# A change to a kernel

A Trainium2 kernel in Tile for eight cores. Each change is traced through the code before it is run; then its result is given, and at the end why.

## The inputs

From the reference program:

~~~python
kernel_name = 'mk_prb_d1_jaxref_r8_5d4ddb'
_drawn_inputs = setup_float32
def setup_float32(seed: int=0):
    np.random.seed(seed)
    _w = jnp.asarray
    def _L0_attn_setup():
        import jax, jax.numpy as jnp
        import numpy as np
        B, S, D = (2, 256, 128)
        H, DH = (16, 64)
        SCALE = DH ** (-0.5)
        key = jax.random.key(0)
        ks = jax.random.split(key, 5)
        def w(k, shape):
            return jax.random.normal(k, shape, dtype=jnp.float32) * 0.02
        return {'x': jax.random.normal(ks[0], (B, S, D), dtype=jnp.float32), 'Wq': w(ks[1], (D, H * DH)), 'Wk': w(ks[2], (D, H * DH)), 'Wv': w(ks[3], (D, H * DH)), 'Wo': w(ks[4], (H * DH, D)), 'bo': jnp.zeros((D,), dtype=jnp.float32)}
    _L0_attn_in = _L0_attn_setup()
    def _L0_ffn_setup():
        import jax, jax.numpy as jnp
        import numpy as np
        B, T, D, E = (4, 128, 128, 8)
        HD = 4 * D
        key = jax.random.key(0)
        k1, k2, k3, k4 = jax.random.split(key, 4)
        std = 0.5 * D ** (-0.5)
        bound = 3.0 ** 0.5 * std
        x = jax.random.normal(k1, (B, T, D), dtype=jnp.float32)
        router_w = jax.random.normal(k2, (E, D), dtype=jnp.float32) * 0.02
        expert_fc = jax.random.uniform(k3, (E, D, HD), dtype=jnp.float32, minval=-bound, maxval=bound)
        expert_proj = jax.random.normal(k4, (E, D, HD), dtype=jnp.float32) * 0.02
        return {'x': x, 'router_w': router_w, 'expert_fc': expert_fc, 'expert_proj': expert_proj}
    _L0_ffn_in = _L0_ffn_setup()
    _d = {'L0_attn_x': _L0_attn_in['x'], 'L0_attn_Wq': _L0_attn_in['Wq'], 'L0_attn_Wk': _L0_attn_in['Wk'], 'L0_attn_Wv': _L0_attn_in['Wv'], 'L0_attn_Wo': _L0_attn_in['Wo'], 'L0_attn_bo': _L0_attn_in['bo'], 'L0_ffn_router_w': _L0_ffn_in['router_w'], 'L0_ffn_expert_fc': _L0_ffn_in['expert_fc'], 'L0_ffn_expert_proj': _L0_ffn_in['expert_proj']}
    _x0 = _d['L0_attn_x']
    _d['L0_attn_x'] = jax.random.normal(jax.random.fold_in(jax.random.key(0), 1), (1, 2048, 128), dtype=_x0.dtype)
    del _x0
    return _d
def setup_float32(seed=0):
    import zlib
    import numpy as np
    out = dict(_drawn_inputs(seed))
    spreads = {'L0_attn_bo': (0.0, 0.316)}
    factors = {'L0_attn_Wq': 8.0, 'L0_attn_Wk': 8.0, 'L0_attn_Wv': 8.0, 'L0_attn_Wo': 8.0}
    for name, (base, spread) in spreads.items():
        noise = np.random.default_rng([zlib.crc32(name.encode()), seed]).standard_normal(out[name].shape)
        drawn = base * np.exp(spread * noise) if base else spread * noise
        out[name] = jnp.asarray(drawn.astype(out[name].dtype))
    for name, factor in factors.items():
        out[name] = (out[name] * factor).astype(out[name].dtype)
    return out
def setup_inputs():
    return {k: jnp.asarray(v).astype(jnp.bfloat16) for k, v in setup_float32(0).items()}
~~~

## The kernel

This version passes the check below.

~~~python
from contextlib import ExitStack
import concourse.bass as bass
from concourse import mybir
from concourse.masks import make_identity
BF = mybir.dt.bfloat16
F32 = mybir.dt.float32
ALU = mybir.AluOpType
ACTF = mybir.ActivationFunctionType
AX = mybir.AxisListType
ENG = mybir.EngineType
CORES = ("core_a", "core_b", "hbm")
GROUP = [list(range(8))]
LIMIT = 64.0
def input_shard_spec():
    return {
        "L0_attn_x": (None, CORES, None),
        "L0_attn_Wq": (None, CORES),
        "L0_attn_Wk": (None, CORES),
        "L0_attn_Wv": (None, CORES),
        "L0_ffn_expert_proj": (CORES, None, None),
    }
def sync_dep(tc, later, earlier, why):
    tc.add_manual_dep(later.ins, earlier.ins.name,
                      mybir.DependencyInfo(mybir.DependencyClass.Sync, mybir.DependencyReason.DATA), reason=why)
def kernel(tc, ins, outs):
    nc = tc.nc
    out = outs[0]
    x, wq, wk, wv = (ins["L0_attn_" + n] for n in ("x", "Wq", "Wk", "Wv"))
    wo, bo = ins["L0_attn_Wo"], ins["L0_attn_bo"]
    rw, fc, proj = (ins["L0_ffn_" + n] for n in ("router_w", "expert_fc", "expert_proj"))
    with tc.sbuf_pool(name="const", bufs=1) as cp, tc.sbuf_pool(name="work", bufs=2) as wp, \
            tc.sbuf_pool(name="pp", bufs=9) as pp, \
            tc.psum_pool(name="ps", bufs=2) as ps, tc.psum_pool(name="pb", bufs=2) as pb, tc.psum_pool(name="pa", bufs=1) as pa, \
            tc.manual_schedule(engines={ENG.PE, ENG.Activation, ENG.DVE, ENG.SP, ENG.Pool}), ExitStack() as stack:
        def C(shape, dt, name):
            return cp.tile(shape, dt, name=name)
        def S():
            return ps.tile([128, 2, 512], F32, name="S", tag="S")
        def B(dt=F32):
            return pb.tile([128, 512 if dt == F32 else 1024], dt, name="B", tag="B")
        exchange = []
        def post(key, last, dst, src, **pattern):
            cc, sems, shared = exchange[-1]
            if key not in shared:
                shared[key] = [next(sems), 0, []]
            entry = shared[key]
            entry[1] += cc.remote_dma_broadcast_einops(dst, src, remote_sem=entry[0], **pattern)
            entry[2].append(dst)
            if last:
                cc.wait_inc(entry[0], entry[1], acquire=entry[2])
        def gather(key, dst, src, last=True):
            post(key, last, dst, src, repeat="R p f -> S p R f")
        def alltoall(key, dst, src, last=True):
            post(key, last, dst, src, rearrange="R p S f -> S p R f")
        xt = [C([128, 128], BF, f"xt{t}") for t in range(2)]
        wk_s, wq_s, wv_s = C([128, 128], BF, "wk_s"), C([128, 128], BF, "wq_s"), C([128, 128], BF, "wv_s")
        nc.sync.dma_start(out=xt[0][:], in_=x[0, 0:128])
        nc.gpsimd.dma_start(out=wk_s[:], in_=wk[:, :])
        nc.sync.dma_start(out=xt[1][:], in_=x[0, 128:256])
        nc.sync.dma_start(out=wq_s[:], in_=wq[:, :])
        nc.sync.dma_start(out=wv_s[:], in_=wv[:, :])
        rw_s = C([8, 128], BF, "rw_s")
        nc.sync.dma_start(out=rw_s[:], in_=rw[:, :])
        pj_s = C([128, 512], BF, "pj_s")
        nc.sync.dma_start(out=pj_s[:], in_=proj[0])
        eps = C([128, 1], F32, "eps")
        nc.vector.memset(eps[:], 1e-5)
        warm = wp.tile([128, 1], F32, name="warm")
        nc.scalar.activation(warm[:], eps[:], ACTF.Sqrt)
        acc = [pa.tile([128, 512], F32, name=f"acc{i}") for i in range(2)]
        zero = C([128, 512], BF, "zero")
        nc.vector.memset(zero[:], 0.0)
        def spin(n, w=512):
            for _ in range(n):
                nc.tensor.matmul(acc[1][:, 0:w], lhsT=zero[:, 0:128], rhs=zero[:, 0:w], start=True, stop=True)
        spin(6)
        ident = C([128, 128], BF, "ident")
        make_identity(nc, ident[:])
        ones = C([128, 128], BF, "ones")
        nc.gpsimd.memset(ones[:], 1.0)
        iota8 = C([128, 8], F32, "iota8")
        nc.gpsimd.iota(iota8[:], pattern=[[1, 8]], base=0, channel_multiplier=0,
                       allow_small_or_imprecise_dtypes=True)
        v1 = C([128, 16, 2, 65], BF, "v1")
        nc.gpsimd.memset(v1[:, :, :, 64:65], 1.0)
        xall = [C([128, 8, 32 * nb], BF, f"xall{g}") for g, nb in enumerate((1, 3, 4))]
        pjt = C([128, 8, 512], BF, "pjt")
        kT = C([128, 2048], BF, "kT")
        qT = C([128, 8, 256], BF, "qT")
        otr = [C([128, 8, 128], BF, f"otr{t}") for t in range(2)]
        yall = [C([128, 8, 128], BF, f"yall{t}") for t in range(2)]
        accf = C([128, 2, 128], F32, "accf")
        og = [C([128, 8, 128], BF, f"og{u}") for u in range(2)]
        rest = C([128, 2, 8, 32], BF, "rest")
        ksq, qsq = C([128, 2048], BF, "ksq"), C([128, 2048], BF, "qsq")
        big = C([128, 4], BF, "big")
        y7 = [C([128, 128], BF, f"y7{u}") for u in range(2)]
        bigs = C([128, 8, 4], BF, "bigs")
        heads = C([128, 2], BF, "heads")
        unsafe = C([1, 1], mybir.dt.int32, "unsafe")
        mask = C([128, 2, 8], F32, "mask")
        xown = C([128, 2, 128], BF, "xown")
        shared = xall + [pjt, otr[0], otr[1], yall[0], yall[1], og[0], og[1], rest, bigs]
        cc = stack.enter_context(tc.collective(replica_groups=GROUP, shared_outs=[t[:] for t in shared], sems=13))
        exchange.append((cc, iter(cc.sems), {}))
        mvs, sds, xtp, evac = [], [], [], []
        raw = ps.tile([128, 2, 1024], BF, name="raw", tag="S")
        for t in range(2):
            nc.tensor.transpose(raw[:, 0, t * 128:(t + 1) * 128], xt[t][:], ident[:])
        for t in range(2):
            st = wp.tile([128, 6], F32, name="st")
            mv = C([128, 2], F32, f"mv{t}")
            nc.vector.bn_stats(out=st[:], in_=xt[t][:])
            nc.vector.bn_aggr(out=mv[:], in_=st[:])
            sd = wp.tile([128, 1], F32, name="sd")
            nc.scalar.activation(sd[:], mv[:, 1:2], ACTF.Sqrt, bias=eps[:])
            sds.append(sd)
            mvs.append(mv)
        for t in range(2):
            rstd = wp.tile([128, 1], F32, name="rstd")
            nc.vector.reciprocal(rstd[:], sds[t][:])
            xn = wp.tile([128, 128], BF, name="xn")
            nc.vector.tensor_scalar(out=xn[:], in0=xt[t][:], scalar1=mvs[t][:, 0:1], scalar2=rstd[:],
                                    op0=ALU.subtract, op1=ALU.mult)
            xtp.append(B(BF))
            nc.tensor.transpose(xtp[t][:, 0:128], xn[:], ident[:])
        evac.append(nc.vector.tensor_copy(xown[:, 0], xtp[0][:, 0:128]))
        nc.tensor.transpose(raw[:, 0, 256:264], rw_s[:], ident[0:8, 0:8])
        evac.append(nc.vector.tensor_copy(xown[:, 1], xtp[1][:, 0:128]))
        nc.scalar.activation(warm[:], eps[:], ACTF.Exp)
        xraw = C([128, 264], BF, "xraw")
        nc.vector.tensor_copy(xraw[:], raw[:, 0, 0:264])
        bo_b = C([128, 128], BF, "bo_b")
        wo_s = C([128, 8, 128], BF, "wo_s")
        fc_s = [C([128, 2, 512], BF, f"fc_s{i}") for i in range(4)]
        late = [nc.sync.dma_start(out=fc_s[i][:], in_=fc[2 * i:2 * i + 2].rearrange("e d h -> d e h")) for i in range(4)]
        late.append(nc.sync.dma_start(out=bo_b[:], in_=bo[:].unsqueeze(0).broadcast_to([128, 128])))
        late.append(nc.sync.dma_start(out=wo_s[:], in_=wo.rearrange("(r p) d -> p r d", p=128)))
        for d in late:
            sync_dep(tc, d, evac[1], "the exchange of the tokens goes first on the DMA engines")
        for c in range(4):
            nc.tensor.matmul(acc[0][:, c * 128:(c + 1) * 128], lhsT=pj_s[:, c * 128:(c + 1) * 128], rhs=ident[:],
                             start=(c == 0), stop=True, skip_group_check=True)
        pjo = C([128, 512], BF, "pjo")
        nc.scalar.copy(pjo[:], acc[0][:])
        gather("x0", xall[0][:], xown[:, 0, 0:32])
        gather("x1", xall[1][:], xown[:, 0, 32:128])
        gather("x2", xall[2][:], xown[:, 1])
        gather("pj", pjt[:], pjo[:])
        nc.gpsimd.memset(heads[:], 0.0)
        nc.gpsimd.memset(heads[0:64, 0:1], 1.0)
        nc.gpsimd.memset(heads[64:128, 1:2], 1.0)
        lgs = C([128, 3, 8], F32, "lgs")
        def routing_mm():
            lg = B()
            for t in range(3):
                nc.tensor.matmul(lg[:, t * 8:t * 8 + 8], lhsT=xraw[:, t * 128:(t + 1) * 128] if t < 2 else ones[:],
                                 rhs=xraw[:, 256:264], start=(t == 0), stop=True, skip_group_check=True)
            nc.vector.tensor_copy(lgs[:].rearrange("p t e -> p (t e)"), lg[:, 0:24])
        mx8 = C([128, 2, 8], F32, "mx8")
        ix8 = C([128, 2, 8], mybir.dt.uint32, "ix8")
        ixf = C([128, 2], F32, "ixf")
        off = C([128, 2, 8], F32, "off")
        def routing_mean():
            for t in range(2):
                nc.gpsimd.tensor_scalar(out=off[:, t], in0=lgs[:, 2], scalar1=mvs[t][:, 0:1], scalar2=None, op0=ALU.mult)
            nc.gpsimd.tensor_tensor(lgs[:, 0:2], lgs[:, 0:2], off[:], op=ALU.subtract)
        def routing():
            for t in range(2):
                nc.vector.max(out=mx8[:, t], in_=lgs[:, t])
                nc.vector.max_index(out=ix8[:, t], in_max=mx8[:, t], in_values=lgs[:, t])
        def masks():
            nc.gpsimd.tensor_copy(ixf[:], ix8[:, :, 0])
            for t in range(2):
                nc.gpsimd.tensor_scalar(out=mask[:, t], in0=iota8[:], scalar1=ixf[:, t:t + 1], scalar2=None,
                                        op0=ALU.is_equal)
        def residual_start():
            for t in range(2):
                nc.gpsimd.tensor_tensor(accf[:, t], xt[t][:], bo_b[:], op=ALU.add)
        def square(dst, src):
            nc.gpsimd.tensor_tensor(dst, src, src, op=ALU.mult)
        def block(b):
            g, i = (0, 0) if b < 1 else (1, b - 1) if b < 4 else (2, b - 4)
            return xall[g][:, :, 32 * i:32 * i + 32]
        def keys(k, nk):
            g, i = (0, k) if k < 2 else (1, k - 2) if k < 8 else (2, k - 8)
            return xall[g][:].rearrange("p r f -> p (r f)")[:, i * 128:(i + nk) * 128]
        def q_mm(dst, j):
            nc.tensor.matmul(dst, lhsT=wq_s[:], rhs=block(j),
                             start=True, stop=True, skip_group_check=True)
        def q_one(j):
            s = B()
            q_mm(s[:, 0:256], j)
            nc.vector.tensor_copy(qT[:, j], s[:, 0:256])
        def q_two(j):
            s = B()
            q_mm(s[:, 0:256], j)
            q_mm(s[:, 256:512], j + 1)
            nc.vector.tensor_copy(qT[:, j:j + 2].rearrange("p j q -> p (j q)"), s[:])
        def k_mm(dst, k0, nk):
            nc.tensor.matmul(dst, lhsT=wk_s[:], rhs=keys(k0, nk), start=True, stop=True, skip_group_check=True)
        def k_copy(src, k0, nk):
            nc.vector.tensor_copy(kT[:, k0 * 128:(k0 + nk) * 128], src)
        def k_four(s, k0):
            k_mm(s[:], k0, 4)
            k_copy(s[:], k0, 4)
        def v_four(s, k0):
            for i in range(4):
                k = k0 + i
                nc.tensor.matmul(s[:, i * 128:(i + 1) * 128], lhsT=keys(k, 1), rhs=wv_s[:],
                                 start=(i == 0), stop=True, skip_group_check=True)
            nc.vector.tensor_copy(v1[:, k0:k0 + 4, :, 0:64], s[:].rearrange("p (k h d) -> p k h d", k=4, h=2))
        sS, pS, accs = {}, {}, {}
        def QK(n):
            j, kk = n // 8, n % 8
            s = sS[n] = S()
            ni, q0, nq = (2, 0, 256) if j < 7 else (4, 128 * (kk // 4), 128)
            for i in range(ni):
                k = (kk * 2 + i) if j < 7 else (kk % 4) * 4 + i
                for h in range(2):
                    hs = slice(64 * h, 64 * h + 64)
                    nc.tensor.matmul(s[:, h, i * nq:(i + 1) * nq], lhsT=kT[hs, k * 128:(k + 1) * 128],
                                     rhs=qT[hs, j, q0:q0 + nq], start=(i == 0), stop=True, skip_group_check=True)
        def EXP(n):
            p = pS[n] = pp.tile([128, 2, 512], BF, name="p")
            nc.scalar.activation(p[:], sS.pop(n)[:], ACTF.Exp, scale=0.125)
        def PV(n):
            j, kk = n // 8, n % 8
            p = pS.pop(n)
            if j == 7:
                for i in range(4):
                    k = (kk % 4) * 4 + i
                    for h in range(2):
                        nc.tensor.matmul(acc[kk // 4][:, h * 65:h * 65 + 65], lhsT=p[:, h, i * 128:(i + 1) * 128],
                                         rhs=v1[:, k, h, :], start=(k == 0 and h == 0), stop=(k == 15),
                                         skip_group_check=True)
                return
            for i in range(2):
                k = kk * 2 + i
                for h in range(2):
                    for u in range(2):
                        c = (h * 2 + u) * 65
                        for rb in range(2):
                            rs = slice(64 * rb, 64 * rb + 64)
                            nc.tensor.matmul(acc[rb][:, c:c + 65],
                                             lhsT=p[rs, h, i * 256 + u * 128:i * 256 + (u + 1) * 128],
                                             rhs=v1[rs, k, h, :],
                                             start=(k == 0 and h == 0 and u == 0), stop=(k == 15),
                                             skip_group_check=True)
        ons = {}
        def normalise(j):
            on = ons[j] = wp.tile([128, 2, 2, 64], BF, name="on")
            rl = wp.tile([128, 4, 1], F32, name="rl")
            half = wp.tile([128, 260], F32, name="half")
            nc.vector.tensor_copy(half[:], acc[0][:, 0:260])
            osum = wp.tile([128, 4, 65], F32, name="osum")
            nc.vector.tensor_tensor(osum[:].rearrange("p a b -> p (a b)"), acc[1][:, 0:260], half[:], op=ALU.add)
            nc.vector.reciprocal(rl[:], osum[:, :, 64:65])
            nc.vector.tensor_tensor(on[:].rearrange("p u h d -> p h u d"),
                                    osum[:, :, 0:64].rearrange("p (h u) d -> p h u d", h=2),
                                    rl[:].rearrange("p (h u) o -> p h u o", h=2).broadcast_to([128, 2, 2, 64]),
                                    op=ALU.mult)
        def normalise_last(u):
            on = wp.tile([128, 2, 64], BF, name="on7")
            ons[u] = on[:]
            rl = wp.tile([128, 2, 1], F32, name="rl7")
            src = acc[u][:, 0:130].rearrange("p (h d) -> p h d", d=65)
            nc.vector.reciprocal(rl[:], src[:, :, 64:65])
            nc.vector.tensor_tensor(on[:], src[:, :, 0:64], rl[:].broadcast_to([128, 2, 64]), op=ALU.mult)
        def send_last(u):
            s = B()
            nc.tensor.matmul(s[:, 0:128], lhsT=ons.pop(u).rearrange("p h d -> p (h d)"), rhs=ident[:], start=True, stop=True)
            ot = wp.tile([128, 128], BF, name="ot7")
            nc.vector.tensor_copy(ot[:], s[:, 0:128])
            gather(f"og{u}", og[u][:], ot[:])
        hl = C([128, 2, 128], BF, "hl")
        def split():
            nc.vector.tensor_copy(hl[:, 0], accf[:, 1])
            nc.vector.tensor_tensor(hl[:, 1], accf[:, 1], hl[:, 0], op=ALU.subtract)
        def residual():
            s = B()
            for i in range(2):
                nc.tensor.matmul(s[:, 32 * i:32 * i + 32], lhsT=hl[:, i], rhs=ident[:, 96:128], start=(i == 0), stop=True,
                                 skip_group_check=True)
            rt = wp.tile([128, 64], BF, name="rt")
            nc.vector.tensor_copy(rt[:], s[:, 0:64])
            for i in range(2):
                gather("rest", rest[:, i], rt[:, 32 * i:32 * i + 32], last=(i == 1))
        ys = {}
        def output_last(u):
            s = ys[u] = B()
            for i in range(2):
                nc.tensor.matmul(s[:, 0:128], lhsT=rest[:, i, 4 * u:4 * u + 4].rearrange("p r f -> p (r f)"), rhs=ident[:],
                                 start=(i == 0), stop=False)
            for r in range(8):
                nc.tensor.matmul(s[:, 0:128], lhsT=og[u][:, r], rhs=wo_s[:, r], start=False, stop=(r == 7))
        def store_last(u):
            y = y7[u]
            nc.vector.tensor_copy(y[:], ys.pop(u)[:, 0:128])
            queue = nc.scalar if u == 0 else nc.sync
            queue.dma_start(out=out[0].rearrange("(r t p) d -> r t p d", t=2, p=128)[4 * u:4 * u + 4, 1, 96:128], in_=y[:])
        def norms(src, c):
            s = B()
            for i in range(16):
                nc.tensor.matmul(s[:, 2 * i:2 * i + 2], lhsT=src[:, i * 128:(i + 1) * 128], rhs=heads[:],
                                 start=(i == 0), stop=True, skip_group_check=True)
            nc.vector.tensor_reduce(out=big[:, c:c + 2], in_=s[:, 0:32].rearrange("p (i h) -> p h i", h=2), axis=AX.X, op=ALU.max)
        top = C([32, 1], BF, "top")
        def norms_max():
            s = B()
            nc.tensor.matmul(s[0:32, 0:128], lhsT=bigs[:].rearrange("p r c -> p (r c)"), rhs=ident[:], start=True, stop=True)
            nc.vector.tensor_reduce(out=top[:], in_=s[0:32, 0:128], axis=AX.X, op=ALU.max)
        def norms_flag():
            s = B()
            nc.tensor.matmul(s[0:1, 0:32], lhsT=top[:], rhs=ident[0:32, 0:32], start=True, stop=True)
            tops = wp.tile([1, 8, 4], F32, name="tops")
            nc.vector.tensor_copy(tops[:].rearrange("p r c -> p (r c)"), s[0:1, 0:32])
            nc.vector.tensor_tensor(tops[:, :, 0:2], tops[:, :, 0:2], tops[:, :, 2:4], op=ALU.mult)
            most = wp.tile([1, 1], F32, name="most")
            nc.vector.tensor_reduce(out=most[:], in_=tops[:, :, 0:2], axis=AX.XY, op=ALU.max)
            nc.vector.tensor_scalar(out=unsafe[:], in0=most[:], scalar1=float((8 * LIMIT) ** 2), scalar2=None, op0=ALU.is_gt)
        onall = C([128, 32, 64], BF, "onall")
        headf = C([128, 2], F32, "headf")
        def guarded():
            nc.vector.tensor_copy(headf[:], heads[:])
            with tc.For_i(0, 2) as h:
                mine = wp.tile([128, 1], F32, name="mine")
                nc.vector.tensor_copy(mine[:], headf[:, bass.ds(h, 1)])
                vh = wp.tile([128, 16, 64], BF, name="vh")
                nc.vector.tensor_copy(vh[:].rearrange("p k d -> p k () d"), v1[:, :, bass.ds(h, 1), 0:64])
                with tc.For_i(0, 16) as i:
                    qc = wp.tile([128, 128], BF, name="qc")
                    nc.vector.tensor_scalar(out=qc[:], in0=qT[:].rearrange("p j q -> p (j q)")[:, bass.ds(i * 128, 128)],
                                            scalar1=mine[:], scalar2=None, op0=ALU.mult)
                    ss = [S(), S()]
                    for c in range(4):
                        nc.tensor.matmul(ss[c // 2][:, c % 2], lhsT=qc[:], rhs=kT[:, c * 512:(c + 1) * 512], start=True, stop=True)
                    mx = wp.tile([128, 2], F32, name="mx")
                    for c in range(2):
                        nc.vector.tensor_reduce(out=mx[:, c:c + 1], in_=ss[c][:].rearrange("p b f -> p (b f)"), axis=AX.X, op=ALU.max)
                    nm = wp.tile([128, 1], F32, name="nm")
                    nc.vector.tensor_tensor(nm[:], mx[:, 0:1], mx[:, 1:2], op=ALU.max)
                    nc.vector.tensor_scalar_mul(nm[:], nm[:], -0.125)
                    pg = wp.tile([128, 2, 1024], BF, name="pg")
                    ls = wp.tile([128, 2], F32, name="ls")
                    for c in range(2):
                        nc.scalar.activation(pg[:, c], ss[c][:].rearrange("p b f -> p (b f)"), ACTF.Exp, bias=nm[:],
                                             scale=0.125, accum_out=ls[:, c:c + 1])
                    rg = wp.tile([128, 1], F32, name="rg")
                    nc.vector.tensor_tensor(rg[:], ls[:, 0:1], ls[:, 1:2], op=ALU.add)
                    nc.vector.reciprocal(rg[:], rg[:])
                    pt = wp.tile([128, 16, 128], BF, name="pt")
                    for c in range(2):
                        tp = B(BF)
                        for k in range(8):
                            nc.tensor.transpose(tp[:, k * 128:(k + 1) * 128], pg[:, c, k * 128:(k + 1) * 128], ident[:])
                        nc.vector.tensor_copy(pt[:, 8 * c:8 * c + 8].rearrange("p c f -> p (c f)"), tp[:])
                    for k in range(16):
                        nc.tensor.matmul(acc[0][:, 0:64], lhsT=pt[:, k], rhs=vh[:, k], start=(k == 0), stop=(k == 15))
                    nc.vector.tensor_scalar(out=onall[:, bass.ds(i * 2 + h, 1)].rearrange("p o d -> p (o d)"), in0=acc[0][:, 0:64],
                                            scalar1=rg[:], scalar2=None, op0=ALU.mult)
        hqs, hrs = {}, {}
        def expert_h(e, b):
            s = B()
            for c in range(2):
                nc.tensor.matmul(s[:, c * 256:(c + 1) * 256],
                                 lhsT=fc_s[e // 2][:, e % 2, (2 * b + c) * 128:(2 * b + c + 1) * 128],
                                 rhs=xown[:].rearrange("p t f -> p (t f)"), start=(c == 0), stop=True, skip_group_check=True)
            hr = pp.tile([128, 512], BF, name="hr", bufs=4)
            nc.vector.tensor_scalar_max(hr[:], s[:], 0.0)
            if b == 0:
                hqs[e] = wp.tile([128, 4, 256], BF, name="hq")
            nc.gpsimd.tensor_tensor(hqs[e][:, 2 * b:2 * b + 2].rearrange("p c f -> p (c f)"), hr[:], hr[:], op=ALU.mult)
        def expert_o(e):
            s = B()
            hq = hqs.pop(e)
            for t in range(2):
                for c in range(4):
                    nc.tensor.matmul(s[:, t * 128:(t + 1) * 128], lhsT=hq[:, c, t * 128:(t + 1) * 128],
                                     rhs=pjt[:, e, c * 128:(c + 1) * 128], start=(t == 0 and c == 0), stop=(c == 3),
                                     skip_group_check=True)
            for t in range(2):
                nc.vector.scalar_tensor_tensor(out=accf[:, t], in0=s[:, t * 128:(t + 1) * 128],
                                               scalar=mask[:, t, e:e + 1], in1=accf[:, t], op0=ALU.mult, op1=ALU.add)
        def send(j):
            on = ons.pop(j)
            ot = wp.tile([128, 8, 32], BF, name="ot")
            s = B()
            for u in range(2):
                nc.tensor.matmul(s[:, u * 128:(u + 1) * 128], lhsT=on[:, u].rearrange("p h d -> p (h d)"),
                                 rhs=ident[:], start=(u == 0), stop=True, skip_group_check=True)
            nc.vector.tensor_copy(ot[:].rearrange("p r f -> p (r f)"), s[:, 0:256])
            alltoall("o" + "0000112"[j], otr[j // 4][:, :, 32 * (j % 4):32 * (j % 4) + 32], ot[:], last=j in (3, 5, 6))
        def output(t, lo, hi, key, last=True):
            s = B()
            for r in range(8):
                nc.tensor.matmul(s[0:hi, 0:128], lhsT=otr[t][:, r, 0:hi], rhs=wo_s[:, r], start=(r == 0), stop=(r == 7))
            y = wp.tile([128, 128], BF, name="y")
            nc.vector.tensor_tensor(y[lo:hi], s[lo:hi, 0:128], accf[lo:hi, t], op=ALU.add)
            gather(key, yall[t][lo:hi], y[lo:hi], last=last)
        def store(t, lo, hi, queue):
            queue.dma_start(out=out[0].rearrange("(r t p) d -> t p r d", t=2, p=128)[t, lo:hi], in_=yall[t][lo:hi])
        s = B()
        s1 = B()
        k_mm(s1[:, 0:256], 0, 2)
        q_mm(s[:, 0:256], 0)
        nc.scalar.copy(qT[:, 0], s[:, 0:256])
        k_copy(s1[:, 0:256], 0, 2)
        k_mm(acc[0][:], 2, 4)
        k_mm(acc[1][:, 0:256], 6, 2)
        QK(0)
        k_copy(acc[0][:, 0:256], 2, 2)
        QK(1)
        k_copy(acc[0][:, 256:512], 4, 2)
        k_copy(acc[1][:, 0:256], 6, 2)
        events = {}
        def at(n, f, *a):
            events.setdefault(n, []).append(lambda: f(*a))
        at(0, lambda: k_four(B(), 8))
        at(1, lambda: k_four(B(), 12))
        at(2, lambda: v_four(acc[0], 0))
        at(2, lambda: v_four(acc[1], 4))
        at(3, lambda: v_four(B(), 8))
        at(3, lambda: v_four(B(), 12))
        at(5, q_one, 1)
        at(7, residual_start)
        at(7, routing_mm)
        at(7, routing_mean)
        at(12, routing)
        at(12, masks)
        for i, n in enumerate((16, 17, 18, 19)):
            at(n, lambda i=i: square(ksq[:, i * 512:(i + 1) * 512], kT[:, i * 512:(i + 1) * 512]))
        for i, n in enumerate((26, 27, 33, 49)):
            at(n, lambda i=i: square(qsq[:, i * 512:(i + 1) * 512], qT[:, 2 * i:2 * i + 2].rearrange("p j q -> p (j q)")))
        for j in range(7):
            at(8 * j + 8, normalise, j)
            at(8 * j + 11, send, j)
        at(6, q_one, 2)
        at(19, q_two, 3)
        for e, n in enumerate((9, 13, 21, 23, 29, 37, 39, 45)):
            at(n, expert_h, e, 0)
            at(n, expert_h, e, 1)
        for e, n in enumerate((15, 17, 25, 31, 33, 41, 47, 49)):
            at(n, expert_o, e)
        at(27, q_two, 5)
        at(43, q_one, 7)
        at(35, norms, ksq, 0)
        at(51, norms, qsq, 2)
        at(51, lambda: gather("big", bigs[:], big[:]))
        at(50, split)
        at(51, residual)
        at(53, output, 0, 0, 128, "y0", False)
        at(55, output, 1, 0, 64, "y0")
        at(55, store, 0, 0, 128, nc.sync)
        at(55, store, 1, 0, 64, nc.sync)
        at(55, norms_max)
        at(57, norms_flag)
        at(63, output, 1, 64, 96, "y1")
        at(63, store, 1, 64, 96, nc.sync)
        at(64, normalise_last, 1)
        at(64, output_last, 0)
        at(64, send_last, 1)
        at(64, store_last, 0)
        at(64, output_last, 1)
        at(64, store_last, 1)
        at(60, normalise_last, 0)
        at(61, send_last, 0)
        pv_at = {0: 4, 1: 5, 2: 5, 3: 6, 4: 6, 5: 7, 6: 8, 7: 8}
        for n in range(9, 56, 2):
            pv_at[n - 1] = n + 1
        for j in range(1, 8):
            pv_at[8 * j] = 8 * j + 2
        for n in range(64 + 1):
            if 0 < n and n + 1 < 64:
                QK(n + 1)
            if n < 64:
                EXP(n)
            for i in range(64):
                if pv_at.get(i, i + 1) == n:
                    PV(i)
            for ev in events.get(n, ()):
                ev()
            if n == 60:
                flag = nc.values_load(unsafe[0:1, 0:1], min_val=0, max_val=1)
        stack.close()
        with tc.If(flag != 0):
            with tc.collective(replica_groups=GROUP, shared_outs=[t[:] for t in otr + yall + og], sems=6) as cc:
                exchange.append((cc, iter(cc.sems), {}))
                guarded()
                for j in range(7):
                    ons[j] = onall[:, 4 * j:4 * j + 4].rearrange("p (u h) d -> p u h d", u=2)
                    send(j)
                for u in range(2):
                    ons[u] = onall[:, 28 + 2 * u:30 + 2 * u]
                    send_last(u)
                output(0, 0, 128, "y0", False)
                output(1, 0, 96, "y0")
                store(0, 0, 128, nc.sync)
                store(1, 0, 96, nc.sync)
                for u in range(2):
                    output_last(u)
                    store_last(u)
~~~

## The check

Each version is built for the chip and then run in the instruction-level simulator with its race detector on. The run must end, and the outputs must be finite and agree with the reference within bounds. A version can fail by a data race, a semaphore race, a deadlock, NaN or inf, wrong values, a read of memory that it has not written, or a refusal by the build. The simulator fills memory that was never written with NaN and refuses most reads of bytes that still belong to an earlier tile. Tile gives a tile its slot at its first write; tiles of one tag take their slots in the order in which the code first writes them, while other ready work may be reordered; a deadlock over slots is found when the kernel is built.

## Change 1, to the kernel above

~~~diff
--- before.py
+++ after.py
@@ -90,18 +90,18 @@
         otr = [C([128, 8, 128], BF, f"otr{t}") for t in range(2)]
         yall = [C([128, 8, 128], BF, f"yall{t}") for t in range(2)]
         accf = C([128, 2, 128], F32, "accf")
-        og = [C([128, 8, 128], BF, f"og{u}") for u in range(2)]
+        og = [C([128, 8, 64 if u else 128], BF, f"og{u}") for u in range(3)]
         rest = C([128, 2, 8, 32], BF, "rest")
         ksq, qsq = C([128, 2048], BF, "ksq"), C([128, 2048], BF, "qsq")
         big = C([128, 4], BF, "big")
-        y7 = [C([128, 128], BF, f"y7{u}") for u in range(2)]
+        y7 = [C([128, 128], BF, f"y7{u}") for u in range(3)]
         bigs = C([128, 8, 4], BF, "bigs")
         heads = C([128, 2], BF, "heads")
         unsafe = C([1, 1], mybir.dt.int32, "unsafe")
         mask = C([128, 2, 8], F32, "mask")
         xown = C([128, 2, 128], BF, "xown")
-        shared = xall + [pjt, otr[0], otr[1], yall[0], yall[1], og[0], og[1], rest, bigs]
-        cc = stack.enter_context(tc.collective(replica_groups=GROUP, shared_outs=[t[:] for t in shared], sems=13))
+        shared = xall + [pjt, otr[0], otr[1], yall[0], yall[1], og[0], og[1], og[2], rest, bigs]
+        cc = stack.enter_context(tc.collective(replica_groups=GROUP, shared_outs=[t[:] for t in shared], sems=14))
         exchange.append((cc, iter(cc.sems), {}))
         mvs, sds, xtp, evac = [], [], [], []
         raw = ps.tile([128, 2, 1024], BF, name="raw", tag="S")
@@ -210,13 +210,14 @@
                 nc.tensor.matmul(s[:, i * 128:(i + 1) * 128], lhsT=keys(k, 1), rhs=wv_s[:],
                                  start=(i == 0), stop=True, skip_group_check=True)
             nc.vector.tensor_copy(v1[:, k0:k0 + 4, :, 0:64], s[:].rearrange("p (k h d) -> p k h d", k=4, h=2))
-        sS, pS, accs = {}, {}, {}
+        LAST = [(0, 128, 4 * i, 4) for i in range(4)] + [(q, 64, k, 8) for q in (128, 192) for k in (0, 8)]
+        sS, pS = {}, {}
         def QK(n):
             j, kk = n // 8, n % 8
             s = sS[n] = S()
-            ni, q0, nq = (2, 0, 256) if j < 7 else (4, 128 * (kk // 4), 128)
+            q0, nq, k0, ni = (0, 256, 2 * kk, 2) if j < 7 else LAST[kk]
             for i in range(ni):
-                k = (kk * 2 + i) if j < 7 else (kk % 4) * 4 + i
+                k = k0 + i
                 for h in range(2):
                     hs = slice(64 * h, 64 * h + 64)
                     nc.tensor.matmul(s[:, h, i * nq:(i + 1) * nq], lhsT=kT[hs, k * 128:(k + 1) * 128],
@@ -228,11 +229,15 @@
             j, kk = n // 8, n % 8
             p = pS.pop(n)
             if j == 7:
-                for i in range(4):
-                    k = (kk % 4) * 4 + i
+                q0, nq, k0, ni = LAST[kk]
+                for i in range(ni):
+                    k = k0 + i
                     for h in range(2):
-                        nc.tensor.matmul(acc[kk // 4][:, h * 65:h * 65 + 65], lhsT=p[:, h, i * 128:(i + 1) * 128],
-                                         rhs=v1[:, k, h, :], start=(k == 0 and h == 0), stop=(k == 15),
+                        if nq == 128:
+                            o, start = acc[0][:, h * 65:h * 65 + 65], k == 0 and h == 0
+                        else:
+                            o, start = acc[q0 == 128][64 * h:64 * h + 64, 0:65], k == 0
+                        nc.tensor.matmul(o, lhsT=p[:, h, i * nq:(i + 1) * nq], rhs=v1[:, k, h, :], start=start, stop=(k == 15),
                                          skip_group_check=True)
                 return
             for i in range(2):
@@ -261,17 +266,35 @@
                                     rl[:].rearrange("p (h u) o -> p h u o", h=2).broadcast_to([128, 2, 2, 64]),
                                     op=ALU.mult)
         def normalise_last(u):
-            on = wp.tile([128, 2, 64], BF, name="on7")
+            if u == 0:
+                on = wp.tile([128, 2, 64], BF, name="on7")
+                rl = wp.tile([128, 2, 1], F32, name="rl7")
+                src = acc[0][:, 0:130].rearrange("p (h d) -> p h d", d=65)
+                nc.vector.reciprocal(rl[:], src[:, :, 64:65])
+                nc.vector.tensor_tensor(on[:], src[:, :, 0:64], rl[:].broadcast_to([128, 2, 64]), op=ALU.mult)
+            else:
+                on = wp.tile([128, 64], BF, name="on8")
+                rl = wp.tile([128, 1], F32, name="rl8")
+                nc.vector.reciprocal(rl[:], acc[u == 1][:, 64:65])
+                nc.vector.tensor_scalar(out=on[:], in0=acc[u == 1][:, 0:64], scalar1=rl[:], scalar2=None, op0=ALU.mult)
             ons[u] = on[:]
-            rl = wp.tile([128, 2, 1], F32, name="rl7")
-            src = acc[u][:, 0:130].rearrange("p (h d) -> p h d", d=65)
-            nc.vector.reciprocal(rl[:], src[:, :, 64:65])
-            nc.vector.tensor_tensor(on[:], src[:, :, 0:64], rl[:].broadcast_to([128, 2, 64]), op=ALU.mult)
-        def send_last(u):
-            s = B()
-            nc.tensor.matmul(s[:, 0:128], lhsT=ons.pop(u).rearrange("p h d -> p (h d)"), rhs=ident[:], start=True, stop=True)
+        def turn(on):
+            s = B()
+            nc.tensor.matmul(s[:, 0:128], lhsT=on.rearrange("p h d -> p (h d)"), rhs=ident[:], start=True, stop=True)
             ot = wp.tile([128, 128], BF, name="ot7")
             nc.vector.tensor_copy(ot[:], s[:, 0:128])
+            return ot
+        def send_last(u):
+            on = ons.pop(u)
+            if u == 0:
+                gather("og0", og[0][:], turn(on)[:])
+                return
+            s = B()
+            for h in range(2):
+                hs = slice(64 * h, 64 * h + 64)
+                nc.tensor.matmul(s[hs, 0:64], lhsT=on[hs], rhs=ident[hs, hs], start=True, stop=True, skip_group_check=True)
+            ot = wp.tile([128, 64], BF, name="ot8")
+            nc.vector.tensor_copy(ot[:], s[:, 0:64])
             gather(f"og{u}", og[u][:], ot[:])
         hl = C([128, 2, 128], BF, "hl")
         def split():
@@ -287,18 +310,23 @@
             for i in range(2):
                 gather("rest", rest[:, i], rt[:, 32 * i:32 * i + 32], last=(i == 1))
         ys = {}
+        ys = {}
+        PIECES = ((0, 4), (4, 6), (6, 8))
         def output_last(u):
             s = ys[u] = B()
+            lo, hi = PIECES[u]
+            n = 32 * (hi - lo)
             for i in range(2):
-                nc.tensor.matmul(s[:, 0:128], lhsT=rest[:, i, 4 * u:4 * u + 4].rearrange("p r f -> p (r f)"), rhs=ident[:],
+                nc.tensor.matmul(s[0:n, 0:128], lhsT=rest[:, i, lo:hi].rearrange("p r f -> p (r f)"), rhs=ident[:],
                                  start=(i == 0), stop=False)
             for r in range(8):
-                nc.tensor.matmul(s[:, 0:128], lhsT=og[u][:, r], rhs=wo_s[:, r], start=False, stop=(r == 7))
+                nc.tensor.matmul(s[0:n, 0:128], lhsT=og[u][:, r], rhs=wo_s[:, r], start=False, stop=(r == 7))
         def store_last(u):
-            y = y7[u]
-            nc.vector.tensor_copy(y[:], ys.pop(u)[:, 0:128])
+            lo, hi = PIECES[u]
+            y = y7[u][0:32 * (hi - lo)]
+            nc.vector.tensor_copy(y, ys.pop(u)[0:32 * (hi - lo), 0:128])
             queue = nc.scalar if u == 0 else nc.sync
-            queue.dma_start(out=out[0].rearrange("(r t p) d -> r t p d", t=2, p=128)[4 * u:4 * u + 4, 1, 96:128], in_=y[:])
+            queue.dma_start(out=out[0].rearrange("(r t p) d -> r t p d", t=2, p=128)[lo:hi, 1, 96:128], in_=y)
         def norms(src, c):
             s = B()
             for i in range(16):
@@ -447,8 +475,8 @@
         at(35, norms, ksq, 0)
         at(51, norms, qsq, 2)
         at(51, lambda: gather("big", bigs[:], big[:]))
-        at(50, split)
-        at(51, residual)
+        at(54, split)
+        at(57, residual)
         at(53, output, 0, 0, 128, "y0", False)
         at(55, output, 1, 0, 64, "y0")
         at(55, store, 0, 0, 128, nc.sync)
@@ -457,14 +485,16 @@
         at(57, norms_flag)
         at(63, output, 1, 64, 96, "y1")
         at(63, store, 1, 64, 96, nc.sync)
-        at(64, normalise_last, 1)
+        at(62, normalise_last, 1)
+        at(63, send_last, 1)
+        at(64, normalise_last, 2)
         at(64, output_last, 0)
-        at(64, send_last, 1)
+        at(64, send_last, 2)
         at(64, store_last, 0)
         at(64, output_last, 1)
         at(64, store_last, 1)
-        at(60, normalise_last, 0)
-        at(61, send_last, 0)
+        at(64, output_last, 2)
+        at(64, store_last, 2)
         pv_at = {0: 4, 1: 5, 2: 5, 3: 6, 4: 6, 5: 7, 6: 8, 7: 8}
         for n in range(9, 56, 2):
             pv_at[n - 1] = n + 1
@@ -484,19 +514,23 @@
                 flag = nc.values_load(unsafe[0:1, 0:1], min_val=0, max_val=1)
         stack.close()
         with tc.If(flag != 0):
-            with tc.collective(replica_groups=GROUP, shared_outs=[t[:] for t in otr + yall + og], sems=6) as cc:
+            with tc.collective(replica_groups=GROUP, shared_outs=[t[:] for t in otr + yall + og], sems=7) as cc:
                 exchange.append((cc, iter(cc.sems), {}))
                 guarded()
                 for j in range(7):
                     ons[j] = onall[:, 4 * j:4 * j + 4].rearrange("p (u h) d -> p u h d", u=2)
                     send(j)
                 for u in range(2):
-                    ons[u] = onall[:, 28 + 2 * u:30 + 2 * u]
-                    send_last(u)
+                    ot = turn(onall[:, 28 + 2 * u:30 + 2 * u])
+                    if u == 0:
+                        gather("og0", og[0][:], ot[:])
+                    else:
+                        for i in range(2):
+                            gather(f"og{i + 1}", og[i + 1][:], ot[:, 64 * i:64 * i + 64])
                 output(0, 0, 128, "y0", False)
                 output(1, 0, 96, "y0")
                 store(0, 0, 128, nc.sync)
                 store(1, 0, 96, nc.sync)
-                for u in range(2):
+                for u in range(3):
                     output_last(u)
                     store_last(u)
~~~

### Trace

1. The hunks, in order.
- `og` becomes three tiles (128, 64 and 64 wide), `y7` becomes three, `shared` gains `og[2]`, and `sems` goes from 13 to 14.
- `LAST` describes block 7. Steps 0 to 3 cover queries 0:128 with four key tiles each. Steps 4, 5 cover queries 128:192 and steps 6, 7 cover 192:256, with eight key tiles each. `QK` reads it.
- `PV` for block 7 writes `acc[0]` for the first piece, then 64-partition halves of `acc[1]` and `acc[0]`.
- `normalise_last` and `send_last` take u of 0, 1, 2. `turn` holds the old transpose. New tags are `on8`, `rl8` and `ot8`.
- `output_last` and `store_last` work from `PIECES`.
- `split` moves to 54 and `residual` to 57. The events of the last block are rewritten.
- The guarded branch uses `turn`, seven semaphores and three outputs.

2. Semaphore counts. The keys the main part could use are x0, x1, x2, pj, o0, o1, o2, og0, og1, og2, rest, big, y0 and y1, which is fourteen. The branch could use o0, o1, o2, og0, og1, og2 and y0, which is seven. Both constants cover the keys. Which keys are really posted depends on the events and is counted in step 6.

3. `QK` and `EXP` shapes. For n=56, `LAST[0]` gives q0=0, nq=128, k0=0, ni=4, so columns 0:512 of each bank are filled. For n=60, (128, 64, 0, 8) gives 8×64=512 columns. For n=63, (192, 64, 8, 8) gives keys 8 to 15 and queries 192:256. Every `S` column is written before `EXP` reads it. Heads 0 and 1 use different row tiles but separate banks, `s[:, 0]` and `s[:, 1]`. Nothing is left unwritten here.

4. `PV` in block 7. For n=60, `acc[q0 == 128]` is `acc[1]`. Head 0 writes partitions 0:64 and head 1 writes 64:128, columns 0:65. Does the start flag of head 1 clear head 0's bits? The Trainium skill's page on PSUM says that a first matmul clears the bank only over the quadrants it writes. Head 0 holds quadrants 0 and 1, head 1 holds 2 and 3, so the two groups are independent. The contraction is over 128 rows, so no second row tile arises. For n=62, `acc[False]` is `acc[0]`, and k=0 restarts both halves there.

5. Order on `acc`. `PV(59)` is issued at 60, `PV(61)` at 62, `PV(62)` at 63 and `PV(63)` at 64, by the default i+1. `normalise_last(1)` at 62 comes after `PV(61)`, since the loop calls `PV` before the events, and reads `acc[1]`. `normalise_last(2)` at 64 comes after `PV(63)` and reads `acc[0]`. The first piece, finished in `acc[0]` by `PV(59)`, must be read between 60 and the restart at 63. What reads it?

6. The events. The changed list holds `at(62, normalise_last, 1)`, `at(63, send_last, 1)`, `at(64, normalise_last, 2)` and `at(64, send_last, 2)`. The diff deletes `at(60, normalise_last, 0)` and `at(61, send_last, 0)`, and no added line puts them back. So `ons[0]` is set to block 0's value early, popped by `send(0)` at 11, and never set for the last block. `gather("og0", ...)` in `send_last` is never called in the main part. Thirteen of the fourteen semaphores are taken; the spare one alone is no error shown by the printed lines.

7. Who writes `og[0]` before its first read? `at(64, output_last, 0)` remains, and it runs `nc.tensor.matmul(s[0:n, 0:128], lhsT=og[u][:, r], ...)` with u=0, for r from 0 to 7. The tile comes from `C`, a pool of one buffer with its own name. Its only writers are the gather inside `send_last` when u is 0 and the gather in the guarded branch. The first is never called. The second stands after `stack.close()`, later in the program, and only when the flag is set. No memset touches it. Listing it in `shared_outs` names it as a destination but puts no bytes there. So all eight matmuls take 128×128 operands that nobody has written, on every core, on every schedule. The wait that the gather carried, `cc.wait_inc` for "og0", is gone as well.

8. `send_last(1)` and `send_last(2)`. The matmuls use `on[hs]` and `ident[hs, hs]`, so row tiles 0 and 64 both write one bank of `s`, in partitions 0:64 and 64:128. The Trainium skill's PSUM page quotes a warning that different row tiles may not access one bank at the same time; its measured collision is for the same bank and quadrant. Here the quadrants differ. The warning leaves this a possible bank conflict, not a certain one.

9. Output pieces. `PIECES` gives n of 128, 64 and 64. For u=1, `rest[:, i, 4:6]` is 64 columns and `og[1][:, r]` is 64 wide, so rows 0:64 of `s` are written and stored to `lo:hi` = 4:6. For u=2 the range is 6:8. Shapes agree with the 32 rows per core. Both reads follow their gathers at 63 and 64.

10. `split` and `residual`. `expert_o` ends at 49, so `accf` is complete by 54. `residual` at 57 sends "rest" before 64. `output` at 53 and 55 only reads `accf`. This closes.

11. Guarded branch. `turn` takes `[128, 2, 64]` slices, and og0, og1 and og2 are all gathered there. It is sound on paper, yet it cannot supply the main part's earlier read.

12. Weighing. The possible bank conflict of step 8 depends on how strictly row tiles are treated. The missing writer of `og[0]` is certain. The simulator fills fresh memory with NaN, but the first event is the read itself. The forecast is a failure by reading `og[0]`, memory that was never written.

Verdict before the run: it reads memory that it has not written, or goes out of bounds (chance of passing: 2 in 100).

### Result

The version read memory that it had not written, or went out of bounds.

~~~text
concourse.bass_interp.WorkerFailure: Worker process crashed during simulation: 1 (exit code 1), 2 (exit code 1), 3 (exit code 1), 5 (exit code 1), 6 (exit code 1), 7 (exit code 1), 8 (exit code 1)
Worker 1 raised RuntimeError: Attempt to read data for sbuf tensor og0_164 (id: 31) accessed memory that's uninitialized
(The other workers' errors are in this exception's `raised`, and on stderr.)
~~~

## Trying a fix

Steps 6 and 7 found this fault. The tensor `og0_164` in Worker 1's RuntimeError is `og[0]`, read by `output_last(0)` at 64. The repair restores both deleted events: `normalise_last` at 60, after `PV(59)` and before `PV(62)` restarts `acc[0]`, and `send_last` at 61.

~~~diff
--- before.py
+++ after.py
@@ -486,4 +486,6 @@
         at(63, output, 1, 64, 96, "y1")
         at(63, store, 1, 64, 96, nc.sync)
+        at(60, normalise_last, 0)
+        at(61, send_last, 0)
         at(62, normalise_last, 1)
         at(63, send_last, 1)
~~~

`PV(59)` finishes the first piece at 60, `normalise_last(0)` reads `acc[0]` there, and the gather at 61 fills `og[0]` with its wait before the matmuls at 64. The keys become fourteen for `sems=14`. The `B` tiles still rotate through two slots without a cycle. The remaining risk is `send_last(1)` and `send_last(2)`, where two row tiles write one bank in different quadrants; the first fault may have hidden a refusal of that. Chance of passing: 77 in 100.

The patched version passed the check.

The pass confirms that the two restored events give `og[0]` its writer before `output_last(0)`, and that the checker accepts fourteen keys on `sems=14`; the patched version was not run on a chip. The patch cures the fault. It gives up no part of the change and adds no order beyond what the producer of the first piece needs. `send_last(1)` and `send_last(2)` still write one bank from two row tiles.

## Why change 1 failed

The message shows the deciding rule: bytes must be written before a plain matmul reads them. Before the change, `at(60, normalise_last, 0)` and `at(61, send_last, 0)` protected the read. They posted the gather into `og[0]`, whose `cc.wait_inc` declares the count that this core's later reads of the acquired buffer wait for.

A chip would be harmed: by the code, `store_last(0)` would write 128 output rows on every core from whatever SBUF held there (not run).

The trace in hindsight. Steps 6 and 7 decided it, and they hold: they list the two deleted events and show that every remaining writer of `og[0]` is absent or later.

Step 8 rightly left its point open with "The warning leaves this a possible bank conflict". The two row tiles write partitions 0:64 and 64:128 of one bank, which are different quadrants. The patched version contains the same matmuls, so the checker accepts them; that pass settles nothing about the chip.

The semaphore counts hold: fourteen keys, thirteen used without og0, and seven in the branch. Step 6 rightly called the spare no shown error.

To carry over. When a change rewrites a schedule of numbered events, list each buffer's producing event beside its consuming event, and check that a deleted producer was re-added before the consumer that remains.
